# A change to a kernel

A Trainium2 kernel in Tile for eight cores. Each change is traced through the code before it is run; then its result is given, and at the end why.

## The inputs

From the reference program:

~~~python
kernel_name = 'mk_seq_postln_d1_jaxref_r4_49c945'
_drawn_inputs = setup_float32
def setup_float32(seed: int=0):
    np.random.seed(seed)
    _w = jnp.asarray
    def _L0_attn_setup():
        import jax, jax.numpy as jnp
        import numpy as np
        DIM_MODEL = 512
        DQK = 64
        DV = 64
        NUM_HEADS = 32
        NUM_GROUPS = 8
        H_PER_G = NUM_HEADS // NUM_GROUPS
        ROPE_THETA = 10000.0
        RMS_EPS = 1e-06
        def _rope(x):
            d = x.shape[-1]
            s = x.shape[-2]
            inv_freq = 1.0 / ROPE_THETA ** (jnp.arange(0, d, 2, dtype=jnp.float32) / d)
            ang = jnp.arange(s, dtype=jnp.float32)[:, None] * inv_freq[None, :]
            cos, sin = (jnp.cos(ang), jnp.sin(ang))
            x1, x2 = (x[..., :d // 2], x[..., d // 2:])
            return jnp.concatenate([x1 * cos - x2 * sin, x2 * cos + x1 * sin], axis=-1)
        key = jax.random.key(0)
        k1, k2, k3 = jax.random.split(key, 3)
        b, s = (2, 512)
        concat = NUM_HEADS * DQK + NUM_GROUPS * (DQK + DV)
        x = jax.random.normal(k1, (b, s, DIM_MODEL), dtype=jnp.float32)
        w_in = jax.random.normal(k2, (concat, DIM_MODEL), dtype=jnp.float32) * DIM_MODEL ** (-0.5)
        w_out = jax.random.normal(k3, (DIM_MODEL, NUM_HEADS * DV), dtype=jnp.float32) * (NUM_HEADS * DV) ** (-0.5)
        rms_w = jnp.ones((DIM_MODEL,), dtype=jnp.float32)
        return {'x': x, 'w_in': w_in, 'w_out': w_out, 'rms_w': rms_w}
    _L0_attn_in = _L0_attn_setup()
    def _L0_ffn_setup():
        import jax, jax.numpy as jnp
        import numpy as np
        def ternary_quantize(t, threshold, scale):
            return jnp.where(t > threshold, scale, jnp.where(t < -threshold, -scale, 0.0)).astype(t.dtype)
        key = jax.random.key(0)
        k1, k2, k3 = jax.random.split(key, 3)
        B, S, D = (4, 1024, 512)
        x = jax.random.normal(k1, (B, S, D), dtype=jnp.float32)
        weight = jax.random.normal(k2, (D, D), dtype=jnp.float32) * 0.02
        rram_variation = jax.random.normal(k3, (D, D), dtype=jnp.float32) * 0.05
        return {'x': x, 'weight': weight, 'rram_variation': rram_variation}
    _L0_ffn_in = _L0_ffn_setup()
    _d = {'L0_attn_x': _L0_attn_in['x'], 'L0_attn_w_in': _L0_attn_in['w_in'], 'L0_attn_w_out': _L0_attn_in['w_out'], 'L0_attn_rms_w': _L0_attn_in['rms_w'], 'L0_ffn_weight': _L0_ffn_in['weight'], 'L0_ffn_rram_variation': _L0_ffn_in['rram_variation']}
    _x0 = _d['L0_attn_x']
    _d['L0_attn_x'] = jax.random.normal(jax.random.fold_in(jax.random.key(0), 1), (2, 1024, 512), dtype=_x0.dtype)
    del _x0
    return _d
def setup_float32(seed=0):
    import zlib
    import numpy as np
    out = dict(_drawn_inputs(seed))
    spreads = {'L0_attn_rms_w': (1.0, 0.2)}
    factors = {}
    for name, (base, spread) in spreads.items():
        noise = np.random.default_rng([zlib.crc32(name.encode()), seed]).standard_normal(out[name].shape)
        drawn = base * np.exp(spread * noise) if base else spread * noise
        out[name] = jnp.asarray(drawn.astype(out[name].dtype))
    for name, factor in factors.items():
        out[name] = (out[name] * factor).astype(out[name].dtype)
    return out
def setup_inputs():
    return {k: jnp.asarray(v).astype(jnp.bfloat16) for k, v in setup_float32(0).items()}
~~~

## The kernel

This version passes the check below. Lines that stand in the diff are not repeated here, as marked.

~~~python
import numpy as np
import ml_dtypes
# ... lines 3 to 8 stand in the diff
BF = mybir.dt.bfloat16
F32 = mybir.dt.float32
bf16 = ml_dtypes.bfloat16
def input_shard_spec():
    return {
        "L0_attn_x": ("core_a", None, None),
        "L0_attn_w_out": (None, ("core_b", "hbm")),
    }
def _peer(arm, r):
    lg = arm.logical - arm.logical % 8 + r
    ph = logical_to_physical_core_id(lg, arm.node_id_4, trn_type="TRN2")
    pa = PhysicalAddress.from_phys(ph, node_id=arm.node_id_4)
    return pa, get_dma_mask_from_physical(int(arm) % 128, ph)
def _pick(mask, lo, n):
    e = [k for k in range(16) if mask >> k & 1]
    return sum(1 << k for k in e[lo:lo + n])
def _tables():
    d, s = 64, 1024
    inv = 1.0 / 10000.0 ** (np.arange(0, d, 2, dtype=np.float32) / d)
    ang = np.arange(s, dtype=np.float32)[:, None] * inv[None, :].astype(np.float32)
    cos, sin = np.cos(ang).T, np.sin(ang).T
    c = np.concatenate([cos] * 4, 0)
    sn = np.concatenate([-sin, sin, -sin, sin], 0)
    ident = np.eye(128, dtype=np.float32)
    rot = np.zeros((128, 128), np.float32)
# ... lines 34 to 40 stand in the diff
    x, w_in, w_out = ins["L0_attn_x"], ins["L0_attn_w_in"], ins["L0_attn_w_out"]
    rms_w, fw, fv = ins["L0_attn_rms_w"], ins["L0_ffn_weight"], ins["L0_ffn_rram_variation"]
    out = outs[0]
    tcos, tsin, tmat, tpair = _tables()
    dcos = nc.inline_tensor(tcos, name="tcos")
    dsin = nc.inline_tensor(tsin, name="tsin")
    dmat = nc.inline_tensor(tmat, name="tmat")
    dpair = nc.inline_tensor(tpair, name="tpair")
    def mm(o, l, r, start, stop):
        nc.tensor.matmul(o, lhsT=l, rhs=r, start=start, stop=stop, skip_group_check=True)
    with (
        tc.tile_pool(name="const", bufs=1) as cp,
        tc.tile_pool(name="work", bufs=2) as wp,
        tc.tile_pool(name="psS", bufs=2, space=bass.MemoryType.PSUM) as psS,
        tc.tile_pool(name="psO", bufs=2, space=bass.MemoryType.PSUM) as psO,
        tc.tile_pool(name="psM", bufs=2, space=bass.MemoryType.PSUM) as psM,
        tc.manual_schedule(engines={ET.PE, ET.Activation, ET.SP, ET.Pool, ET.DVE}),
    ):
        xT = cp.tile([128, 4, 1024], BF, name="xT")
        wraw = cp.tile([128, 4, 768], BF, name="wraw")
        rw = cp.tile([128, 4], BF, name="rw")
        mats = cp.tile([128, 512], BF, name="mats")
        ident, rotm, ident2, half = (mats[:, i * 128:(i + 1) * 128] for i in range(4))
        cosT = cp.tile([128, 1024], BF, name="cosT")
        sinT = cp.tile([128, 1024], BF, name="sinT")
        x0 = cp.tile([128, 2, 512], BF, name="x0")
        nc.scalar.dma_start(out=mats[:], in_=dmat[:, :])
        nc.scalar.dma_start(out=x0[:], in_=x[0, 0:256, :].rearrange("(j p) m -> p j m", p=128))
        sq4 = nc.sync.partition_id() % 4
        nc.sync.dma_start_transpose(out=wraw[:, :, 512:640], in_=w_in[bass.ds(sq4 * 128 + 2048, 128), :])
        nc.sync.dma_start_transpose(out=wraw[:, :, 0:512], in_=w_in[bass.ds(sq4 * 512, 512), :])
        nc.sync.dma_start_transpose(out=wraw[:, :, 640:768], in_=w_in[bass.ds(sq4 * 128 + 2560, 128), :])
        nc.scalar.dma_start(out=rw[:], in_=rms_w[:].rearrange("(k p) -> p k", p=128))
        nc.scalar.dma_start(out=cosT[:, 0:256], in_=dcos[:, 0:256])
        nc.scalar.dma_start(out=sinT[:, 0:256], in_=dsin[:, 0:256])
        nc.scalar.preload_act_table_set("natural_log_exp_and_others")
        for b in range(1, 4):
            nc.sync.dma_start_transpose(out=xT[:, :, b * 256:(b + 1) * 256], in_=x[0, b * 256:(b + 1) * 256, :])
        nc.sync.dma_start(out=cosT[:, 256:1024], in_=dcos[:, 256:1024])
        nc.sync.dma_start(out=sinT[:, 256:1024], in_=dsin[:, 256:1024])
        woT = cp.tile([128, 4, 512], BF, name="woT")
        fT = cp.tile([128, 4, 512], BF, name="fT")
        vT = cp.tile([128, 4, 512], BF, name="vT")
# ... lines 84 to 99 stand in the diff
        nc.vector.memset(eps5[:], 1e-5)
        ln33 = cp.tile([128, 1], F32, name="ln33")
        nc.vector.memset(ln33[:], float(np.log(0.33)))
        ones = cp.tile([128, 128], BF, name="ones")
        nc.vector.memset(ones[:], 1.0)
        zeros = cp.tile([128, 512], BF, name="zeros")
# ... lines 106 to 113 stand in the diff
        oT = cp.tile([128, 4, 1024], BF, name="oT")
        wfT = cp.tile([128, 4, 512], BF, name="wfT")
        rb, cs, s4s, qss, qrs = {}, {}, {}, {}, {}
        def clear(e):
            nc.gpsimd.memset(g[e][:], 0.0)
        def scale_w(f):
            if f in (0, 5):
                o, i = wT[:, f], wraw[:, :, 512 + 128 * (f // 5):640 + 128 * (f // 5)]
                (nc.gpsimd if f == 5 else nc.vector).tensor_tensor(
                    out=o, in0=i, in1=rw[:].unsqueeze(2).to_broadcast([128, 4, 128]), op=OP.mult)
            else:
                (nc.gpsimd if f == 4 else nc.vector).tensor_tensor(out=wT[:, f].rearrange("p k (g d) -> p k g d", g=2),
                                        in0=wraw[:, :, 0:512].rearrange("p k (g h d) -> p h k g d", g=2, h=4)[:, f - 1],
                                        in1=rw[:].unsqueeze(2).unsqueeze(3).to_broadcast([128, 4, 2, 64]), op=OP.mult)
        def prep0(b):
            bs = slice(b * 256, (b + 1) * 256)
            sq = wp.tile([128, 4, 256], BF, name="sq")
            if b == 0:
                pt = psM.tile([128, 4, 256], BF, name="ptx", tag="M")
                for j in range(2):
                    for k in range(4):
                        nc.tensor.transpose(pt[:, k, j * 128:(j + 1) * 128], x0[:, j, k * 128:(k + 1) * 128], ident)
                nc.vector.tensor_copy(out=xT[:, :, bs], in_=pt[:])
                nc.scalar.activation(out=sq[:], in_=pt[:], func=AF.Square)
                s4s[b] = sq
                return
            nc.scalar.activation(out=sq[:], in_=xT[:, :, bs], func=AF.Square)
            s2 = wp.tile([128, 2, 256], BF, name="s2")
            nc.vector.tensor_tensor(out=s2[:], in0=sq[:, 0:2, :], in1=sq[:, 2:4, :], op=OP.add)
            s4 = wp.tile([128, 1, 256], BF, name="s4")
            nc.vector.tensor_tensor(out=s4[:], in0=s2[:, 0:1, :], in1=s2[:, 1:2, :], op=OP.add)
            s4s[b] = s4
        def prep1(b):
            bs = slice(b * 256, (b + 1) * 256)
            s4 = s4s.pop(b)
            nk = s4.shape[1]
            ps = psM.tile([128, 258], F32, name="pss", tag="M")
            for k in range(nk):
                mm(ps[:, 0:256], ones[:], s4[:, k, :], k == 0, k == nk - 1)
            for j in range(2):
                for k in range(nk):
                    mm(ps[:, 256 + j:257 + j], s4[:, k, j * 128:(j + 1) * 128], ones[:, 0:1], k == 0, k == nk - 1)
            lr = wp.tile([128, 258], F32, name="lr")
            nc.scalar.activation(out=lr[:], in_=ps[:], func=AF.Ln, scale=1.0 / 512, bias=eps6[:])
            r = cp.tile([128, 258], F32, name=f"rb{b}")
            nc.scalar.activation(out=r[:], in_=lr[:], func=AF.Exp, scale=-0.5)
            c = cp.tile([128, 2, 256], BF, name=f"cs{b}")
            eng = nc.gpsimd if b else nc.vector
            eng.tensor_tensor(out=c[:, 0, :], in0=cosT[:, bs], in1=r[:, 0:256], op=OP.mult)
            eng.tensor_tensor(out=c[:, 1, :], in0=sinT[:, bs], in1=r[:, 0:256], op=OP.mult)
            rb[b], cs[b] = r, c
        early = {}
        def proj(b, f0, n, part=None):
            bs = slice(b * 256, (b + 1) * 256)
            ps = early.pop(b, None)
            done = int(ps is not None)
            if not done:
                ps = psM.tile([128, 512], F32, name="ps", tag="M")
            for j in range(done, part or n):
                for k in range(4):
                    mm(ps[:, j * 256:(j + 1) * 256], wT[:, f0 + j, k, :], xT[:, k, bs], k == 0, k == 3)
            if part:
                early[b] = ps
                return
            if n == 1:
                for j in range(2):
                    for k in range(4):
                        mm(ps[:, 256 + j * 128:384 + j * 128], xT[:, k, b * 256 + j * 128:b * 256 + (j + 1) * 128],
                           wT[:, 5, k, :], k == 0, k == 3)
            if b not in qss:
                qss[b] = wp.tile([128, 5, 256], BF, name="qs")
            nc.scalar.copy(out=qss[b][:, f0:f0 + n, :], in_=ps[:, 0:n * 256].rearrange("p (j t) -> p j t", j=n))
            if n == 1:
                for j in range(2):
                    nc.vector.tensor_scalar(out=v1[:, 2 * b + j, :, 0:64],
                                            in0=ps[:, 256 + j * 128:384 + j * 128].rearrange("p (g d) -> p g d", g=2),
                                            scalar1=rb[b][:, 256 + j:257 + j], scalar2=None, op0=OP.mult)
        def rotate(b):
            qrs[b] = wp.tile([128, 5, 256], BF, name="qr")
            for i in range(4):
                nc.sync.dma_start(out=qrs[b][32 * i:32 * i + 32], in_=qss[b][32 * (i ^ 1):32 * (i ^ 1) + 32])
        def rope(b, f0, n):
            bs = slice(b * 256, (b + 1) * 256)
            qs = qss[b][:, f0:f0 + n, :]
            if b in qrs:
                pr = qrs[b][:, f0:f0 + n, :]
            else:
                pt = psM.tile([128, 512], F32, name="pr", tag="M")
                mm(pt[:, 0:n * 256], rotm, qs.rearrange("p j t -> p (j t)"), True, True)
                pr = pt[:, 0:n * 256].rearrange("p (j t) -> p j t", j=n)
            c = cs[b]
            cb = c[:, 0, :].unsqueeze(1).to_broadcast([128, n, 256])
            sb = c[:, 1, :].unsqueeze(1).to_broadcast([128, n, 256])
            t1 = wp.tile([128, 5, 256], BF, name="t1")
            nc.vector.tensor_tensor(out=t1[:, 0:n], in0=qs, in1=cb, op=OP.mult)
            t2 = wp.tile([128, 5, 256], BF, name="t2")
            nc.vector.tensor_tensor(out=t2[:, 0:n], in0=pr, in1=sb, op=OP.mult)
            nc.vector.tensor_tensor(out=qk[:, f0:f0 + n, bs], in0=t1[:, 0:n], in1=t2[:, 0:n], op=OP.add)
        fu = {}
        def ffn_weights(i):
            a, step = divmod(i, 5)
            f, o = fT[:, a, :], wfT[:, a, :]
            if step == 0:
                fu[a] = [wp.tile([128, 512], BF, name=n) for n in ("ft", "fu")]
            t, u = fu[a]
            if step == 0:
                nc.vector.tensor_scalar(out=t[:], in0=f, scalar1=0.2, scalar2=None, op0=OP.is_gt)
            elif step == 1:
                nc.vector.tensor_scalar(out=u[:], in0=f, scalar1=-0.2, scalar2=None, op0=OP.is_lt)
            elif step == 2:
                nc.vector.tensor_tensor(out=u[:], in0=u[:], in1=t[:], op=OP.subtract)
            elif step == 3:
                nc.vector.tensor_scalar(out=t[:], in0=vT[:, a, :], scalar1=-1 / 0.6, scalar2=None, op0=OP.mult)
            else:
                nc.vector.tensor_tensor(out=o, in0=u[:], in1=t[:], op=OP.add)
        chunks = ((0, 2), (2, 2), (4, 2), (6, 1), (7, 1))
        its = []
        for c, (b0, nb) in enumerate(chunks):
            for h in range(4):
                if nb == 2:
                    its += [(c, h, (b0, b0 + 1), i == 0, i == c) for i, b0 in enumerate([2 * c] + list(range(0, 2 * c, 2)))]
                else:
                    n0 = b0 - 4
                    its += [(c, h, (b0,) + tuple(range(n0)), True, False), (c, h, tuple(range(n0, b0)), False, True)]
        P, po = {}, {}
        rls = cp.tile([128, 8, 4, 2], F32, name="rls")
        def qk_it(n):
            c, h, kbs, diag, last = its[n]
            b0, nb = chunks[c]
            s = psS.tile([128, 2, 512], F32, name="s", tag="S")
            m = 0
            for j, kb in enumerate(kbs):
                q0 = 128 if kb == b0 + 1 else 0
                w = nb * 128 - q0
                for gg in range(2):
                    sl = slice(64 * gg, 64 * gg + 64)
                    mm(s[:, gg, m:m + w], qk[sl, 0, kb * 128:(kb + 1) * 128],
                       qk[sl, 1 + h, b0 * 128 + q0:(b0 + nb) * 128], True, True)
                m += w
            p = wp.tile([128, 2, 512], BF, name="p", bufs=5)
            nc.scalar.activation(out=p[:, :, 0:m], in_=s[:, :, 0:m], func=AF.Exp, scale=0.125)
            if diag:
                if nb == 2:
                    pd = p[:].rearrange("p g (s q) -> p g s q", s=2)[:, :, :, 0:128]
                    pat = [[0, 2], [0, 2], [1, 128]]
                else:
                    pd, pat = p[:, :, 0:128], [[0, 2], [1, 128]]
                nc.gpsimd.affine_select(out=pd, in_=pd, pattern=pat, base=0,
                                        channel_multiplier=-1, compare_op=OP.is_ge, fill=0.0)
            P[n] = p
        def pv_it(n):
            c, h, kbs, diag, last = its[n]
            b0, nb = chunks[c]
            if diag:
                po[c, h] = psO.tile([128, 2, 2, 65], F32, name="po")
            p = P.pop(n)
            first = diag
            m = 0
            for kb in kbs:
                skip = kb == b0 + 1
                for gg in range(2):
                    for qb in range(skip, nb):
                        col = m + (qb - skip) * 128
                        mm(po[c, h][:, gg, qb, :], p[:, gg, col:col + 128], v1[:, kb, gg, :], first, last)
                        first = False
                m += (nb - skip) * 128
            if last:
                o = po.pop((c, h))
                rl = rls[:, b0:b0 + nb, h, :].rearrange("p q (g o) -> p g q o", o=1)
                nc.vector.reciprocal(out=rl, in_=o[:, :, 0:nb, 64:65])
# ... lines 284 to 291 stand in the diff
            ok = wp.tile([128, 32], F32, name="ok")[:, 0:8 * (b - a)]
            nc.vector.tensor_scalar(out=ok, in0=v, scalar1=SAFE, scalar2=None, op0=OP.is_le)
            nc.vector.scalar_tensor_tensor(out=ok, in0=v, scalar=1 / SAFE, in1=ok, op0=OP.is_ge, op1=OP.mult)
            safe = wp.tile([128, 1], BF, name="safe")
# ... lines 296 to 302 stand in the diff
            ta, tb = parts[i]
            rv = nc.values_load(cnt[0:1, i:i + 1], min_val=0, max_val=128)
            with tc.If(rv < 128, preferred_fallthrough_block=False):
                mask = wraw[:].rearrange("p a b -> p (a b)")[:, 0:1920]
                nc.vector.memset(mask, 0.0)
                nc.gpsimd.affine_select(out=mask, in_=mask, pattern=[[-1, 1920]], base=896, channel_multiplier=1,
                                        compare_op=OP.is_ge, fill=-3e38)
                kz = xT[:, 0:2, :]
                nc.vector.memset(kz, 0.0)
                for gg in range(2):
                    sl = slice(64 * gg, 64 * gg + 64)
                    nc.vector.tensor_copy(out=kz[sl, gg, :], in_=qk[sl, 0, :])
                with tc.For_i(ta, tb, 1) as t:
                    with tc.For_i(0, 4, 1) as h:
                        for gg in range(2):
                            s = psS.tile([128, 1024], F32, name="s", tag="S")
                            for k0 in (0, 512):
                                mm(s[:, k0:k0 + 512], qk[:, bass.ds(h + 1, 1), bass.ds(t * 128, 128)], kz[:, gg, k0:k0 + 512], True, True)
                            sc = wp.tile([128, 1024], F32, name="sc", bufs=1)
                            nc.vector.tensor_tensor(out=sc[:], in0=s[:], in1=mask[:, bass.ds(896 - t * 128, 1024)], op=OP.add)
                            mx = wp.tile([128, 1], F32, name="mx")
                            nc.vector.reduce_max(out=mx[:], in_=sc[:], axis=mybir.AxisListType.X)
                            nc.vector.tensor_scalar(out=mx[:], in0=mx[:], scalar1=-0.125, scalar2=None, op0=OP.mult)
                            pr = wp.tile([128, 1024], BF, name="ps_", bufs=1)
                            l = wp.tile([128, 1], F32, name="l")
                            nc.scalar.activation(out=pr[:], in_=sc[:], func=AF.Exp, scale=0.125, bias=mx[:], accum_out=l[:])
                            pt = psM.tile([128, 8, 128], BF, name="ptl", tag="M")
                            for k in range(8):
                                nc.tensor.transpose(pt[:, k, :], pr[:, k * 128:(k + 1) * 128], ident)
                            pT = wp.tile([128, 8, 128], BF, name="pT", bufs=1)
                            nc.vector.tensor_copy(out=pT[:], in_=pt[:])
                            o = psM.tile([128, 64], F32, name="o", tag="M")
                            for k in range(8):
                                mm(o[:], pT[:, k, :], v1[:, k, gg, 0:64], k == 0, k == 7)
                            nc.vector.reciprocal(out=l[:], in_=l[:])
                            nc.vector.tensor_scalar(out=ob[:, bass.ds(t, 1), bass.ds(h * 64 + gg * 256, 64)], in0=o[:].unsqueeze(1),
                                                    scalar1=l[:], scalar2=None, op0=OP.mult)
                for k in range(4):
                    with tc.For_i(ta, tb, 1) as t:
                        pt = psM.tile([128, 128], BF, name="ptt", tag="M")
                        nc.tensor.transpose(pt[:], ob[:, bass.ds(t, 1), k * 128:(k + 1) * 128], ident)
                        nc.vector.tensor_copy(out=oT[:, k, bass.ds(t * 128, 128)], in_=pt[:])
                with tc.For_i(ta, tb, 1) as t:
                    ps = psM.tile([128, 512], F32, name="pw", tag="M")
                    for k in range(4):
                        mm(ps[:], oT[:, k, bass.ds(t * 128, 128)], woT[:, k, :], k == 0, k == 3)
                    nc.vector.tensor_copy(out=snd[i][:, bass.ds(t - ta, 1), :], in_=ps[:].unsqueeze(1))
        def turn(c, hp, pool=psM, tag="M"):
            b0, nb = chunks[c]
            pt = pool.tile([128, 2, 256], BF, name="pt", tag=tag)
            for gg in range(2):
                for qb in range(nb):
                    o = gg * 256 + hp * 128
# ... lines 356 to 376 stand in the diff
            nv = wp.tile([128, 1], F32, name="nv")
            nc.vector.scalar_tensor_tensor(out=nv[:], in0=m2[:, 0:1], scalar=m2[:, 0:1], in1=m2[:, 1:2],
                                           op0=OP.mult, op1=OP.subtract)
            nc.scalar.activation(out=lv[:], in_=nv[:], func=AF.Ln, scale=-1.0, bias=eps5[:])
            res.extend([m2[:, 0:1], lv])
# ... lines 382 to 388 stand in the diff
                f, arg = t[0], t[1:]
                if f == "q":
                    qk_it(int(arg))
                elif f == "p":
                    pv_it(int(arg))
                elif f in "ABC":
                    proj(int(arg), 2 * "ABC".index(f), 2 if f != "C" else 1)
                elif f in "abc":
                    rope(int(arg), 2 * "abc".index(f), 2 if f != "c" else 1)
                elif f == "R":
                    rotate(int(arg))
                elif f == "r":
                    rope(int(arg), 0, 5)
                elif f == "W":
                    pw = psM.tile([128, 512], F32, name="pw", tag="M")
                    for _ in range(int(arg)):
                        mm(pw[:], ones[:], zeros[:], True, True)
                elif f == "Z":
                    clear(int(arg))
                elif f == "H":
                    with tc.high_priority(offset=int(arg.split(":")[0])):
                        run(arg.split(":")[1].replace(",", " "))
                elif f == "k":
                    proj(int(arg), 0, 2, 1)
                elif t == "L":
                    load_res()
                elif f == "w":
                    scale_w(int(arg))
                elif f == "s":
                    prep0(int(arg))
                elif f == "S":
                    prep1(int(arg))
                elif f == "f":
                    ffn_weights(int(arg))
# ... lines 423 to 436 stand in the diff
                for k in ks:
                    for i, ps in enumerate(go[e, t]):
# ... lines 439 to 445 stand in the diff
                    (nc.scalar.copy if eng[i] == "a" else nc.vector.tensor_copy)(out=snd[e][:, t, i * w:(i + 1) * w], in_=p_[:, 0:w])
            def send(e):
                for arm in tc.SwitchCoreId([ET.Pool]):
                    me = arm.logical % 8
                    tr = []
                    def put(s, d, pa, mask):
# ... lines 452 to 564 stand in the diff
                    go[f"m{e}{t}"] = lambda e=e, t=t: part0(e, t)
# ... lines 566 to 575 stand in the diff
~~~

## The check

Each version is built for the chip and then run in the instruction-level simulator with its race detector on. The run must end, and the outputs must be finite and agree with the reference within bounds. A version can fail by a data race, a semaphore race, a deadlock, NaN or inf, wrong values, a read of memory that it has not written, or a refusal by the build. The simulator fills memory that was never written with NaN and refuses most reads of bytes that still belong to an earlier tile. Tile gives a tile its slot at its first write; tiles of one tag take their slots in the order in which the code first writes them, while other ready work may be reordered; a deadlock over slots is found when the kernel is built.

## Change 1, to the kernel above

~~~diff
--- before.py
+++ after.py
@@ -3,6 +3,9 @@
 from concourse import mybir, bass
 from concourse.libnrt import (PhysicalAddress, get_dma_mask_from_physical, logical_to_physical_core_id)
 ET = mybir.EngineType
+T0 = (0, 512, 768, 896)
+NT = (4, 2, 1, 1)
+NS = (1, 2, 4, 4)
 SAFE = 1e18
 AF = mybir.ActivationFunctionType
 OP = mybir.AluOpType
@@ -34,7 +37,7 @@
     for m in range(128):
         rot[m ^ 32, m] = 1.0
     half = (np.arange(128)[:, None] // 64 == np.arange(128)[None, :] // 64).astype(np.float32)
-    pair = 0.25 * (np.arange(128)[:, None] % 32 == np.arange(128)[None, :] % 32)
+    pair = np.concatenate([(np.arange(128)[:, None] % r == np.arange(128)[None, :] % r) * (r / 128) for r in (64, 32)], 1)
     return c.astype(bf16), sn.astype(bf16), np.concatenate([ident, rot, 2 * ident, half], 1).astype(bf16), pair.astype(np.float32)
 def kernel(tc, ins, outs):
     nc = tc.nc
@@ -84,16 +87,16 @@
         nc.sync.dma_start_transpose(out=woT[:], in_=w_out[:, :])
         nc.sync.dma_start_transpose(out=fT[:], in_=fw[:, :])
         nc.sync.dma_start_transpose(out=vT[:], in_=fv[:, :])
-        pair = cp.tile([128, 128], F32, name="pair")
-        xres = [cp.tile([128, 128 if e == 2 else 512], BF, name=f"xres{e}") for e in range(3)]
+        pair = cp.tile([128, 256], F32, name="pair")
+        xres = [cp.tile([128, 512 // NS[e]], BF, name=f"xres{e}") for e in range(4)]
         def load_res():
             nc.sync.dma_start(out=pair[:], in_=dpair[:, :])
             nc.sync.dma_start(out=xres[0][:], in_=x[0, bass.ds(sq4 * 128, 128), :])
-            for t in range(3):
-                nc.sync.dma_start(out=xres[1][32 * t:32 * t + 32, :], in_=x[0, bass.ds(sq4 * 32 + 512 + 128 * t, 32), :])
-            for o in range(4):
-                nc.sync.dma_start(out=xres[2][32 * o:32 * o + 32, :],
-                                  in_=x[0, bass.ds(sq4 * 32 + 896, 32), o * 128:(o + 1) * 128])
+            for e in range(1, 4):
+                n, w = 128 // NS[e], 512 // NS[e]
+                for o in range(NS[e]):
+                    nc.sync.dma_start(out=xres[e][n * o:n * o + n, :],
+                                      in_=x[0, bass.ds(sq4 * n + T0[e], n), o * w:(o + 1) * w])
         eps6 = cp.tile([128, 1], F32, name="eps6")
         nc.vector.memset(eps6[:], 1e-6)
         eps5 = cp.tile([128, 1], F32, name="eps5")
@@ -106,8 +109,8 @@
         nc.vector.memset(zeros[:], 0.0)
         v1 = cp.tile([128, 8, 2, 65], BF, name="v1")
         nc.vector.memset(v1[:, :, :, 64:65], 1.0)
-        rcv = [cp.tile([128, 4, 128 if e == 2 else 512], BF, name=f"rcv{e}") for e in range(3)]
-        g = [cp.tile([128, (8, 6, 2)[e], 512], BF, name=f"g{e}") for e in range(3)]
+        rcv = [cp.tile([128, 4, 512 // NS[e]], BF, name=f"rcv{e}") for e in range(4)]
+        g = [cp.tile([128, 2 * NT[e], 512], BF, name=f"g{e}") for e in range(4)]
         wT = cp.tile([128, 6, 4, 128], BF, name="wT")
         qk = cp.tile([128, 5, 1024], BF, name="qk")
         ob = cp.tile([128, 8, 512], BF, name="ob")
@@ -284,8 +287,8 @@
                 nc.vector.tensor_tensor(
                     out=ob[:, b0:b0 + nb, :].rearrange("p q (g h d) -> p g q h d", g=2, h=4)[:, :, :, h, :],
                     in0=o[:, :, 0:nb, 0:64], in1=rl.to_broadcast([128, 2, nb, 64]), op=OP.mult)
-        cnt = cp.tile([128, 3], mybir.dt.int32, name="cnt")
-        parts = ((0, 4), (4, 7), (7, 8))
+        cnt = cp.tile([128, 4], mybir.dt.int32, name="cnt")
+        parts = ((0, 4), (4, 6), (6, 7), (7, 8))
         def check(i):
             a, b = parts[i]
             v = rls[:, a:b].rearrange("p t h g -> p (t h g)")
@@ -296,7 +299,7 @@
             nc.vector.tensor_reduce(out=safe[:], in_=ok, axis=mybir.AxisListType.X, op=OP.min)
             go["safe"] = safe
         def vote(i):
-            n = (psS if i == 2 else psM).tile([128, 1], F32, name="n", tag="S" if i == 2 else "M")
+            n = (psS if i == 3 else psM).tile([128, 1], F32, name="n", tag="S" if i == 3 else "M")
             mm(n[:], ones[:], go["safe"][:], True, True)
             nc.vector.tensor_copy(out=cnt[:, i:i + 1], in_=n[:])
         def fence(i):
@@ -356,21 +359,23 @@
                     nc.tensor.transpose(pt[:, gg, qb * 128:(qb + 1) * 128], ob[:, b0 + qb, o:o + 128], ident)
             nc.vector.tensor_copy(out=oT[:].rearrange("p (g hp) t -> p hp g t", g=2)[:, hp, :, b0 * 128:(b0 + nb) * 128],
                                   in_=pt[:, :, 0:nb * 128])
-        def stats(z, n, split, res):
+        def stats(z, e, res):
             st = wp.tile([128, 6], F32, name="st")
-            nc.vector.bn_stats(out=st[:n], in_=z)
+            nc.vector.bn_stats(out=st[:], in_=z)
             mv = wp.tile([128, 2], F32, name="mv")
-            nc.vector.bn_aggr(out=mv[:n], in_=st[:n])
+            nc.vector.bn_aggr(out=mv[:], in_=st[:])
             lv = wp.tile([128, 1], F32, name="lv")
-            if not split:
-                yield
-                nc.scalar.activation(out=lv[:n], in_=mv[:n, 1:2], func=AF.Ln, bias=eps5[:n])
-                res.extend([mv[:n, 0:1], lv])
+            if NS[e] == 1:
+                yield
+                yield
+                nc.scalar.activation(out=lv[:], in_=mv[:, 1:2], func=AF.Ln, bias=eps5[:])
+                res.extend([mv[:, 0:1], lv])
                 return
             nc.vector.scalar_tensor_tensor(out=mv[:, 1:2], in0=mv[:, 0:1], scalar=mv[:, 0:1], in1=mv[:, 1:2],
                                            op0=OP.mult, op1=OP.add)
-            pm = psO.tile([128, 2], F32, name="pm", tag="po")
-            mm(pm[:], pair[:], mv[:], True, True)
+            yield
+            pm = (psO if e == 3 else psM).tile([128, 2], F32, name="pm", tag="po" if e == 3 else "M")
+            mm(pm[:], pair[:, 64 * NS[e] - 128:64 * NS[e]], mv[:], True, True)
             yield
             m2 = wp.tile([128, 2], F32, name="m2")
             nc.vector.tensor_copy(out=m2[:], in_=pm[:])
@@ -382,7 +387,7 @@
         with tc.tile_pool(name="keep", bufs=1) as kp:
           go = {}
           snd = {}
-          for i in range(3):
+          for i in range(4):
               go[f"K{i}"], go[f"V{i}"], go[f"F{i}"] = (lambda f=f, i=i: f(i) for f in (check, vote, fence))
           def run(tokens):
             for t in tokens.split():
@@ -423,14 +428,15 @@
                 elif f == "T":
                     turn(int(arg[0]), int(arg[1]))
                 else:
-                    go[t]()
-          run("Z0 W4 s0 w0 W3 k0 w1 w2 w4 w5 Z2 Z1 w3 S0 A0 B0 a0 s1 C0 S1 b0 A1 s2 c0 B1 q0 C1 R1 q1 s3 S2 A2 q2 q3 r1 p0 p1 B2 C2 R2 p2 p3 S3")
+                    for _ in range(int(t.split("*")[1]) if "*" in t else 1):
+                        go[t.split("*")[0]]()
+          run("Z0 W4 s0 w0 W3 k0 w1 w2 w4 w5 Z3 Z2 Z1 w3 S0 A0 B0 a0 s1 C0 S1 b0 A1 s2 c0 B1 q0 C1 R1 q1 s3 S2 A2 q2 q3 r1 p0 p1 B2 C2 R2 p2 p3 S3")
           run("q4 q5 A3 q6 q7 p4 p5 B3 q8 q9 r2 p6 p7 C3 R3 L q10 q11 p8 p9 T00 T01 q12 q13 p10 p11 r3")
           with tc.collective(replica_groups=[list(range(8))],
-                             shared_outs=[t[:] for t in rcv + g], sems=6) as cc:
+                             shared_outs=[t[:] for t in rcv + g], sems=8) as cc:
             def part0(e, t, ks=(0, 2, 1, 3)):
-                t0 = (0, 512, 896)[e] + t * 128
-                nh = 2 if e == 2 or (e, t) == (1, 2) else 1
+                t0 = T0[e] + t * 128
+                nh = 2 if e == 3 else 1
                 if (e, t) not in go:
                     go[e, t] = [psM.tile([128, 512], F32, name="pw", tag="M") for _ in range(nh)]
                 w = 512 // nh
@@ -439,7 +445,7 @@
                         mm(ps[:, 0:w], oT[:, k, t0:t0 + 128], woT[:, k, i * w:(i + 1) * w], k == 0, k == 3)
             def part1(e, t, eng):
                 if e not in snd:
-                    snd[e] = kp.tile([128, (4, 3, 1)[e], 512], BF, name=f"snd{e}")
+                    snd[e] = kp.tile([128, NT[e], 512], BF, name=f"snd{e}")
                 ps = go.pop((e, t))
                 w = 512 // len(ps)
                 for i, p_ in enumerate(ps):
@@ -452,113 +458,98 @@
                         tr.append(bass.RemoteDMATransfer(
                             srcs=[bass.Src(s)], dsts=[bass.Dst(d, rid=pa.rid, pnc=pa.pnc, write_sem=cc.sems[e].sem)],
                             dma_engine_mask=mask))
+                    n, w = 128 // NS[e], 512 // NS[e]
                     for i in range(4):
                         pa, m = _peer(arm, me - me % 4 + i)
-                        if e == 0:
-                            put(snd[e][:, i, :], rcv[e][:, me % 4, :], pa, _pick(m, 4 * i, 4))
-                        elif e == 1:
-                            for t in range(3):
-                                put(snd[e][32 * i:32 * i + 32, t, :], rcv[e][32 * t:32 * t + 32, me % 4, :], pa,
-                                    _pick(m, 4 * i + t, 1))
-                        else:
-                            for o in range(4):
-                                put(snd[e][32 * i:32 * i + 32, 0, o * 128:(o + 1) * 128], rcv[e][32 * o:32 * o + 32, me % 4, :],
-                                    pa, _pick(m, 4 * i + o, 1))
+                        r = n * i
+                        for o in range(NS[e]):
+                            put(snd[e][r % 128:r % 128 + n, r // 128, o * w:(o + 1) * w], rcv[e][n * o:n * o + n, me % 4, :],
+                                pa, _pick(m, 4 * i + 4 // NS[e] * o, 4 // NS[e]))
                     cc.remote_dma_fused(tr)
             def receive(e):
-                cc.wait_inc(cc.sems[e], (16, 12, 16)[e], acquire=[rcv[e][:]], expected_ns=3500)
+                cc.wait_inc(cc.sems[e], 16, acquire=[rcv[e][:]], expected_ns=3500)
             def tail(e):
-                split = e == 2
-                n = 96 if e == 1 else 128
-                w = 128 if split else 512
-                z = (psS if e else psM).tile([128, 512], F32, name="z", tag="S" if e else "M")[0:n, 0:w]
-                mm(z, ident2[0:n, 0:n], xres[e][0:n, :], True, False)
+                last = e == 3
+                ns = NS[e]
+                n, w = 128 // ns, 512 // ns
+                z = (psS if last else psM).tile([128, 512], F32, name="z", tag="S" if last else "M")[:, 0:w]
+                mm(z, ident2, xres[e][:], True, False)
                 for i in range(4):
-                    mm(z, ident[0:n, 0:n], rcv[e][0:n, i, :], False, i == 3)
-                if not split:
-                    zs = wp.tile([128, 512], F32, name="zs")[0:n, 0:w]
+                    mm(z, ident, rcv[e][:, i, :], False, i == 3)
+                if not last:
+                    zs = wp.tile([128, 512], F32, name="zs")[:, 0:w]
                     nc.scalar.copy(out=zs, in_=z)
                     z = zs
                 yield
                 res = []
-                yield from stats(z, n, split, res)
+                yield from stats(z, e, res)
                 mean, lv = res
                 sd = wp.tile([128, 1], F32, name="sd")
                 rs = wp.tile([128, 1], F32, name="rs")
-                nc.scalar.activation(out=sd[:n], in_=lv[:n], func=AF.Exp, scale=0.5, bias=ln33[:n])
-                nc.scalar.activation(out=rs[:n], in_=lv[:n], func=AF.Exp, scale=-0.5)
+                nc.scalar.activation(out=sd[:], in_=lv[:], func=AF.Exp, scale=0.5, bias=ln33[:])
+                nc.scalar.activation(out=rs[:], in_=lv[:], func=AF.Exp, scale=-0.5)
                 yield
                 lo = wp.tile([128, 1], F32, name="lo")
-                nc.vector.tensor_tensor(out=lo[:n], in0=mean, in1=sd[:n], op=OP.subtract)
-                a = wp.tile([128, 512], BF, name="a")[0:n, 0:w]
-                nc.vector.tensor_scalar(out=a, in0=z, scalar1=mean, scalar2=sd[:n], op0=OP.subtract, op1=OP.is_gt)
-                nq = wp.tile([128, 512], BF, name="nq")[0:n, 0:w]
-                nc.vector.scalar_tensor_tensor(out=nq, in0=z, scalar=lo[:n], in1=a, op0=OP.is_lt, op1=OP.subtract)
-                if not split:
-                    yield
+                nc.vector.tensor_tensor(out=lo[:], in0=mean, in1=sd[:], op=OP.subtract)
+                a = wp.tile([128, 512], BF, name="a")[:, 0:w]
+                nc.vector.tensor_scalar(out=a, in0=z, scalar1=mean, scalar2=sd[:], op0=OP.subtract, op1=OP.is_gt)
+                nq = wp.tile([128, 512], BF, name="nq")[:, 0:w]
+                nc.vector.scalar_tensor_tensor(out=nq, in0=z, scalar=lo[:], in1=a, op0=OP.is_lt, op1=OP.subtract)
+                yield
+                nb = w // 128
                 pt = psM.tile([128, 4, 128], BF, name="pt2", tag="M")
-                for k in range(w // 128):
-                    nc.tensor.transpose(pt[:, k, 0:n], nq[:, k * 128:(k + 1) * 128], ident[0:n, 0:n])
-                if split:
-                    yield
+                for k in range(nb):
+                    nc.tensor.transpose(pt[:, k, :], nq[:, k * 128:(k + 1) * 128], ident)
                 nqT = wp.tile([128, 4, 128], BF, name="nqT")
-                nc.vector.tensor_copy(out=nqT[:, 0:w // 128, 0:n], in_=pt[:, 0:w // 128, 0:n])
-                if not split:
-                    yield
-                x1 = wp.tile([128, 512], F32, name="x1")[0:n, 0:w]
-                nc.vector.tensor_scalar(out=x1, in0=z, scalar1=mean, scalar2=rs[:n], op0=OP.subtract, op1=OP.mult)
-                hp = (psS if split else psM).tile([128, 512], F32, name="hp", tag="S" if split else "M")[0:n, 0:w]
+                nc.vector.tensor_copy(out=nqT[:, 0:nb, :], in_=pt[:, 0:nb, :])
+                yield
+                x1 = wp.tile([128, 512], F32, name="x1")[:, 0:w]
+                nc.vector.tensor_scalar(out=x1, in0=z, scalar1=mean, scalar2=rs[:], op0=OP.subtract, op1=OP.mult)
+                hp = (psS if last else psM).tile([128, 512], F32, name="hp", tag="S" if last else "M")[:, 0:w]
                 for k in range(4):
-                    if split:
-                        for o in range(4):
-                            mm(hp[32 * o:32 * o + 32], nqT[:, 0, 32 * k:32 * k + 32], wfT[:, k, o * 128:(o + 1) * 128], k == 0, k == 3)
-                    else:
-                        mm(hp, nqT[:, k, 0:n], wfT[:, k, :], k == 0, k == 3)
-                yield
-                z2 = wp.tile([128, 512], F32, name="z2")[0:n, 0:w]
+                    for o in range(ns):
+                        mm(hp[n * o:n * o + n], nqT[:, k % nb, n * (k // nb):n * (k // nb) + n], wfT[:, k, o * w:(o + 1) * w],
+                           k == 0, k == 3)
+                yield
+                z2 = wp.tile([128, 512], F32, name="z2")[:, 0:w]
                 nc.vector.scalar_tensor_tensor(out=z2, in0=hp, scalar=0.3, in1=x1, op0=OP.mult, op1=OP.add)
                 res = []
-                if not split:
-                    yield
-                yield from stats(z2, n, split, res)
+                yield from stats(z2, e, res)
                 mean, lv = res
                 rs = wp.tile([128, 1], F32, name="rs2")
-                nc.scalar.activation(out=rs[:n], in_=lv[:n], func=AF.Exp, scale=-0.5)
+                nc.scalar.activation(out=rs[:], in_=lv[:], func=AF.Exp, scale=-0.5)
                 yield
                 o_ = kp.tile([128, w], BF, name=f"o{e}")
-                nc.vector.tensor_scalar(out=o_[0:n], in0=z2, scalar1=mean, scalar2=rs[:n], op0=OP.subtract, op1=OP.mult)
-                yield
-                n_g = (8, 6, 8)[e]
+                nc.vector.tensor_scalar(out=o_[:], in0=z2, scalar1=mean, scalar2=rs[:], op0=OP.subtract, op1=OP.mult)
+                yield
                 for arm in tc.SwitchCoreId([ET.Pool]):
                     me = arm.logical % 8
                     pa, m = _peer(arm, 0)
-                    q, b = me % 4, me // 4
                     tr = []
                     def put(s, d, lo_, n_):
                         tr.append(bass.RemoteDMATransfer(
-                            srcs=[bass.Src(s)], dsts=[bass.Dst(d, rid=pa.rid, pnc=pa.pnc, write_sem=cc.sems[3 + e].sem)],
+                            srcs=[bass.Src(s)], dsts=[bass.Dst(d, rid=pa.rid, pnc=pa.pnc, write_sem=cc.sems[4 + e].sem)],
                             dma_engine_mask=_pick(m, lo_, n_)))
-                    if e == 0:
-                        for o in range(2):
-                            put(o_[:, o * 256:(o + 1) * 256], g[e][:, me, o * 256:(o + 1) * 256], 4 * o, 4)
-                    elif e == 1:
-                        for t in range(3):
-                            put(o_[32 * t:32 * t + 32, :], g[e][32 * q:32 * q + 32, 3 * b + t, :], 2 * t, 2)
-                    else:
-                        for o in range(4):
-                            put(o_[32 * o:32 * o + 32, :], g[e][32 * q:32 * q + 32, b, o * 128:(o + 1) * 128], 2 * o, 2)
+                    r = n * (me % 4)
+                    slot = NT[e] * (me // 4) + r // 128
+                    np_ = max(2, ns)
+                    for i in range(np_):
+                        o, f = i * ns // np_, i * 512 // np_
+                        put(o_[n * o:n * o + n, f - o * w:f - o * w + 512 // np_],
+                            g[e][r % 128:r % 128 + n, slot, f:f + 512 // np_], 8 // np_ * i, 8 // np_)
                     cc.remote_dma_fused(tr)
                 yield
                 for arm in tc.SwitchCoreId([ET.Pool]):
                     if arm.logical % 8 == 0:
-                        cc.wait_inc(cc.sems[3 + e], 8 * n_g, acquire=[g[e][:]], expected_ns=3500)
-                r0, nt = ((0, 4), (512, 3), (896, 1))[e]
+                        cc.wait_inc(cc.sems[4 + e], 64, acquire=[g[e][:]], expected_ns=3500)
+                nt = NT[e]
                 for b in range(2):
-                    nc.sync.dma_start(out=out[b, r0:r0 + nt * 128, :].rearrange("(j p) m -> p j m", p=128),
+                    nc.sync.dma_start(out=out[b, T0[e]:T0[e] + nt * 128, :].rearrange("(j p) m -> p j m", p=128),
                                       in_=g[e][:, nt * b:nt * b + nt, :])
-            for e in range(3):
+                yield
+            for e in range(4):
                 it = tail(e)
-                go[f"t{e}"] = lambda it=it: next(it, None)
+                go[f"t{e}"] = lambda it=it: next(it)
                 go[f"X{e}"] = lambda e=e: send(e)
                 go[f"Y{e}"] = lambda e=e: receive(e)
                 for t in range(4):
@@ -566,10 +557,10 @@
                     go[f"e{e}{t}av"] = lambda e=e, t=t: part1(e, t, "av")
                     go[f"e{e}{t}a"] = lambda e=e, t=t: part1(e, t, "a")
                     go[f"e{e}{t}v"] = lambda e=e, t=t: part1(e, t, "v")
-            go["g2"] = lambda: part0(2, 0, (0, 2))
-            go["G2"] = lambda: part0(2, 0, (1, 3))
+            go["g3"] = lambda: part0(3, 0, (0, 2))
+            go["G3"] = lambda: part0(3, 0, (1, 3))
             go["U4"] = lambda: turn(4, 1, psS, "S")
-            run("K0 q14 q15 p12 p13 T10 T11 f0 f1 q16 q17 f2 f3 m00 e00a p14 p15 V0 f4 f5 f6 m01 e01v q18 q19 f7 m02 e02a p16 p17 f8 f9 m03 e03v q20 q21 F0 X0 p18 q22 f10 f11 p19 q23 f12 f13 "
-                "f14 f15 p20 p21 q24 q25 f16 f17 p22 p23 q26 q27 f18 f19 T20 T21 p24 p25 Y0 t0 t0 t0 m10 e10a q28 q29 t0 p26 p27 m11 e11a q30 q31 t0 p28 p29 t0 t0 "
-                "q32 q33 t0 t0 p30 p31 K1 q34 t0 T30 T31 V1 q35 t0 p32 m12 e12av F1 X1 p33 q36 q37 p34 p35 t0 q38 q39 T40 p36 p37 Y1 t1 p38 p39 g2 K2 U4 V2 t1 G2 e20av F2 X2 "
-                "t1 t1 t1 t1 Y2 t2 t1 t2 t1 t2 t1 t1 t1 t2 t2 t2 t2 t2 t1 " + "t2 " * 7)
+            run("K0 q14 q15 p12 p13 T10 T11 m00 e00a q16 q17 V0 m01 e01v p14 p15 q18 q19 m02 e02a p16 p17 m03 e03v F0 X0 f0 f1 q20 q21 f2 f3 p18 p19 f4 f5 f6 f7 q22 q23 f8 f9 f10 f11 "
+                "p20 p21 f12 f13 f14 q24 q25 f15 f16 f17 p22 p23 Y0 t0 T20 T21 f18 f19 q26 q27 t0*2 p24 p25 t0 m10 e10a K1 q28 q29 t0 V1 p26 p27 t0 m11 e11v q30 q31 F1 X1 t0 p28 p29 t0 "
+                "q32 q33 t0*2 p30 p31 K2 q34 T30 T31 t0 V2 q35 p32 t0 m20 e20v F2 X2 t0 p33 q36 q37 Y1 t1 t1*2 p34 p35 t1 q38 q39 t1 p36 T40 p37 t1 p38 t1 p39 g3 U4 K3 V3 G3 e30av F3 X3 "
+                "t1 Y2 t2 t1*2 t2 t1 t2 t1 t2*2 t2*2 Y3 t3 t2*2 t3*2 t1 t3*2 t2 t3*2 t2 t3*3 t2 t3*2 t2 t3")
~~~

### Trace

1. Hunks in the diff's order.
   - `T0`, `NT`, `NS`: four row groups (4, 2, 1, 1 row tiles), with 1, 2, 4 and 4 column splits.
   - `pair` becomes [128, 256]: an r=64 matrix beside an r=32 matrix.
   - `xres`, `rcv` and `g` become lists of four. `load_res` loops over e=1..3.
   - `cnt` has four columns. `parts` has four ranges. Vote 3 uses tag "S", the others tag "M".
   - `stats` takes `e`. It has two yields on each path, and `pm` is tag "M" for e=1, 2 and tag "po" for e=3.
   - `sems=8`. `part0` has `nh = 2` only for e=3.
   - `send`, `receive` and `tail` are generalised. `z` and `hp` use tag "S" only for e=3; the others use "M". `next(it)` loses its default.
   - The token string is new, with `*n` repeats.

2. Pair matrix. For NS=2 the slice `pair[:, 64 * NS[e] - 128:64 * NS[e]]` is 0:128, the r=64 half, with weight 64/128 = 0.5 over two partitions. For NS=4 it is 128:256, with weight 0.25 over four. Both match the number of splits, and `load_res` loads `pair` at token L, before any t token.

3. Do shapes and space hold? `g` has 8+4+2+2 = 16 slots of 512, against 8+6+2 before. `rcv` widths are 512+256+128+128 = 1024, against 512+512+128 = 1152. `snd` has 4+2+1+1 = 8, as before. `pair` adds 512 bytes per partition. Growth is negligible.

4. Send indices for e=1: n=64, w=256. For i=0..3, r is 0, 64, 128, 192, so `snd[1][r % 128 ..., r // 128, ...]` covers tiles 0 and 1 and partitions 0 or 64. Destinations are `rcv[1][64*o:64*o+64]` for o=0, 1, which fill all 128 partitions of each sender's slot. `xres[1]` uses row 512 + 64*q, the same rows. For e=3, r is 0, 32, 64, 96 and o=0..3.

5. Semaphore counts. Each peer receives NS pieces with 4/NS engines each, so 4 engines per sender and 16 from four senders, matching `wait_inc(cc.sems[e], 16, ...)`. The gather has `np_` = 2, 2, 4, 4 pieces on 4, 4, 2, 2 engines, so 8 per sender and 64 from eight. Indices e and 4+e stay below 8.

6. Does any generator run out, now that `next(it)` has no default? The yields of `tail` are: after z (1); first `stats` (2, 3); after sd/rs (4); after nq (5); after nqT (6); after `hp` (7); second `stats` (8, 9); after rs2 (10); after `o_` (11); after the send (12); at the end (13). Token totals are 13 for t0, 13 for t1, 13 for t2 and 13 for t3, so every generator finishes and none raises.

7. Which tag-"M" tiles cross a token boundary? `pm` (e=1, 2) lives from call 3 to call 4. `pt2` is consumed inside call 6. `hp` (e<3) is written in call 7 and last read in call 8 by `nc.vector.scalar_tensor_tensor(out=z2, in0=hp, ...)`. `z` for e<3 is copied to `zs` in call 1. So at most one such tile is held per group, and psM has `bufs=2`.

8. Early trips, group 0. Call 7 is the `t0` after `F1 X1`; then `p28 p29`; then call 8. pv_it uses psO only, so no "M" tile intervenes. Call 3 of t0 has no `pm` because NS[0] is 1. `T20 T21` come after call 1, when z is already copied. `m10` and `m11` each take one slot and are emptied by the next e token. Nothing blocks.

9. Middle trip, group 1: `Y1 t1 t1*2 p34 p35 t1 q38 q39 t1 p36 T40 p37 t1 p38 t1 p39 g3 U4 K3 V3 G3 e30av F3 X3 t1`. The calls are 1; 2, 3; 4 after p35; 5 after q39; 6 after p37; 7 after p38. `T40` comes when `pm` is already read in call 4. So after p38, `hp` of group 1 sits in one "M" slot, and its reader z2 comes only in call 8, the `t1` after X3.

10. Between them stands g3, `part0(3, 0, (0, 2))`. There `nh = 2`, so `go[3, 0]` is two tiles from `psM.tile([128, 512], F32, name="pw", tag="M")`. The loop `for k in ks: for i, ps in enumerate(go[e, t])` writes pw0 and then pw1 at k=0. First writes on the tag run pt2, hp, pw0, pw1. pw0 takes the slot of pt2, freed by the nqT copy. pw1 then needs the slot of `hp`: three live tiles on two slots.

11. Can another release satisfy pw1? pw0 is not released before `e30av`, since G3 still accumulates k=1 and 3 into both tiles and part1 copies both. So only z2 can free a slot.

12. Can z2 overtake in time? Its inputs `hp` and `x1` are ready, so reordering on the vector engine is the question. Between g3 and call 8 in code order stand U4's copy of transposes that PE issues after pw1, vote 3's `tensor_copy(out=cnt...)`, the e30 vector copy, and F3. F3 runs `nc.values_load(cnt[0:1, i:i + 1], ...)` and `with tc.If(rv < 128, ...)`, whose body holds vector work. The block is scheduled as one unit, and z2 is written after it; `tc.manual_schedule` also lists PE and DVE. Before the branch there must be cnt column 3, which needs vote 3's matmul, behind g3 on the PE. Thus pw1 waits for z2, z2 stands behind F3, and F3 waits for PE work behind pw1. The cycle closes.

13. Was this hold present before? The old string had `Y1 t1 p38 p39 g2 ... t1 G2 e20av`: group 1 had made only call 1 before g2 and call 2 between g2 and G2. There z was in psS and neither call held an "M" tile, so the two pw tiles had both slots. The new order moves call 7 ahead of g3.

14. Remaining places. U4 and vote 3 use tag "S", and earlier S tiles are read by their exps. At the end, t2's `pm` and `hp` interleave with t1 and t3: t1's `hp` is freed at call 8 before Y2, t2's `pm` is live from call 3 to call 4, and t3's `pt2` is consumed within its call. `hp[n * o:n * o + n]` starts at 0 or 64 for NS=2, which are legal column tile starts in the Trainium skill's tensor engine page. No further fault appears.

15. Weighing. Indices, counts and generator lengths all close. The slot cycle at g3 is independent of timing: two "M" slots, with `hp` of group 1 and both halves of group 3's projection live together. The build should report a deadlock over slots before any simulation. The only doubt is whether the vector read of `hp` could be lifted above F3, which the printed lines speak against.

Verdict before the run: it deadlocks (chance of passing: 6 in 100).

### Result

The version deadlocked.

~~~text
concourse.bass_interp.DeadlockException: Deadlock detected!
Tile pw_4129 (needed by I-4131, InstMatmult from kernel.py::53) is waiting for a slot of tag 'M' of pool 'psM' (bufs=2); all of that tag's slots are held by hp_4109, pw_4128.
If the tiles on a line above must be live at the same time, raise bufs= for their tag or give some of them another tag.
Core 0, ins I-4132, InstMatmult from kernel.py::53 deadlocked waiting for instruction I-4131, InstMatmult from kernel.py::53 to start in instruction I-4132
Core 0, ins I-4133, InstMatmult from kernel.py::53 deadlocked waiting for instruction I-4132, InstMatmult from kernel.py::53 to start in instruction I-4133
Core 0, ins I-4135, InstMatmult from kernel.py::359 deadlocked waiting for instruction I-4133, InstMatmult from kernel.py::53 to start in instruction I-4135
Core 0, ins I-4136, InstMatmult from kernel.py::359 deadlocked waiting for instruction I-4135, InstMatmult from kernel.py::359 to start in instruction I-4136
Core 0, ins I-4137, InstTensorCopy from kernel.py::360 deadlocked waiting for instruction I-4135, InstMatmult from kernel.py::359 to complete in instruction I-4137
Core 0, ins I-4137, InstTensorCopy from kernel.py::360 deadlocked waiting for instruction I-4136, InstMatmult from kernel.py::359 to complete in instruction I-4137
Core 0, ins I-4139, InstTensorScalarPtr from kernel.py::296 deadlocked waiting for instruction I-4137, InstTensorCopy from kernel.py::360 to start in instruction I-4139
Core 0, ins I-4140, InstTensorScalarPtr from kernel.py::297 deadlocked waiting for instruction I-4139, InstTensorScalarPtr from kernel.py::296 to complete in instruction I-4140
Core 0, ins I-4142, InstTensorReduce from kernel.py::299 deadlocked waiting for instruction I
~~~

## Trying a fix

Steps 10 to 12 of the trace found this. The message's `hp_4109` is group 1's `hp`, `pw_4128` is pw0 of g3, and `pw_4129`, needed by I-4131, is pw1. A repair must read `hp` before g3: move call 8, keeping thirteen calls.

~~~diff
--- before.py
+++ after.py
@@ -563,4 +563,4 @@
             run("K0 q14 q15 p12 p13 T10 T11 m00 e00a q16 q17 V0 m01 e01v p14 p15 q18 q19 m02 e02a p16 p17 m03 e03v F0 X0 f0 f1 q20 q21 f2 f3 p18 p19 f4 f5 f6 f7 q22 q23 f8 f9 f10 f11 "
                 "p20 p21 f12 f13 f14 q24 q25 f15 f16 f17 p22 p23 Y0 t0 T20 T21 f18 f19 q26 q27 t0*2 p24 p25 t0 m10 e10a K1 q28 q29 t0 V1 p26 p27 t0 m11 e11v q30 q31 F1 X1 t0 p28 p29 t0 "
-                "q32 q33 t0*2 p30 p31 K2 q34 T30 T31 t0 V2 q35 p32 t0 m20 e20v F2 X2 t0 p33 q36 q37 Y1 t1 t1*2 p34 p35 t1 q38 q39 t1 p36 T40 p37 t1 p38 t1 p39 g3 U4 K3 V3 G3 e30av F3 X3 "
-                "t1 Y2 t2 t1*2 t2 t1 t2 t1 t2*2 t2*2 Y3 t3 t2*2 t3*2 t1 t3*2 t2 t3*2 t2 t3*3 t2 t3*2 t2 t3")
+                "q32 q33 t0*2 p30 p31 K2 q34 T30 T31 t0 V2 q35 p32 t0 m20 e20v F2 X2 t0 p33 q36 q37 Y1 t1 t1*2 p34 p35 t1 q38 q39 t1 p36 T40 p37 t1 p38 t1 p39 t1 g3 U4 K3 V3 G3 e30av F3 X3 "
+                "Y2 t2 t1*2 t2 t1 t2 t1 t2*2 t2*2 Y3 t3 t2*2 t3*2 t1 t3*2 t2 t3*2 t2 t3*3 t2 t3*2 t2 t3")
~~~

With z2 before g3, `hp` and pt2 are both released, so pw0 and pw1 fill the two M slots until `e30av`. Call 8 writes no M tile; `z2` and `mv` then live across F3, whose printed body writes neither. Each generator still gets 13 calls, and the order among the t tokens is unchanged. The remaining risk is a fault in the four-group sends or the closing interleave that the deadlock hid, but the recounted indices and slots close. Chance of passing: 84 in 100.

The patched version passed the check.

The run confirms that the reordered calls break the slot cycle and that the check finds no second fault behind it; it was not run on a chip. The patch cures the fault and keeps the four groups. It gives up placing call 8 after `X3`: z2 and the statistics now precede `g3`. "A repair must read `hp` before g3" is too strong: by the slot count, call 7 could instead follow `X3`, with both `pw` tiles already freed by `e30av`; that order was not run.

## Why change 1 failed

The rule is the one that the message states: a tile waits until one of its tag's slots is free, and `psM` has two for tag `M`. The original kernel was protected because its tail for group 1 held no `M` tile across `g2`, so both `pw` tiles of the split projection had a slot.

On a chip. The build stops while the instructions are being ordered, so no program exists and nothing reaches a chip.

The trace in hindsight. The forecast was right, and steps 9 to 12 decided it. Step 7's list of tiles that cross a token is incomplete: its "at most one such tile" holds only for the tail's own tiles, since the `pw` tiles cross tokens too, two of them for group 3, as step 10 then finds. Steps 7 and 14 also miss that the second `stats` writes another `pm` in call 9, read in call 10. For group 1 both calls are in one `t1*2`, and for group 2 no token between them opens an `M` tile, so it does no harm.

Step 12 leaves `K3` out of its list. The message shows vector work at `check` already queued behind U4's copy, before vote 3 or `F3` matter, so the branch is not needed for the cycle. The doubt left in step 15, whether the read of `hp` could be lifted above `F3`, is settled: the build deadlocked. The patched version supports step 14's finding of no further fault.

To carry over. When a token order or generator split moves a call, list the tiles of each tag still unread at every token boundary, add the tiles the next token holds open at once, and compare the sum with `bufs`. A larger sum means a wait. It is a deadlock when the reads that would free a slot stand behind work that itself waits for the new tile, taking the engines' program order as fixed under a manual schedule.
